# Rework of the embedding feed in a raw-Bass DLRM tower: two one-hot-selected tables instead of four, a gather slot shared by neighbouring units, hot tables loaded and split in halves, and hot rows kept as separate high and low parts

A Trainium2 kernel in raw Bass, reviewed for correctness before it was run.

## The reference

~~~python
import numpy as np
import jax
import jax.numpy as jnp
def _softmax(x, axis=-1):
    return jax.nn.softmax(x, axis=axis)
def _gelu(x):
    return jax.nn.gelu(x, approximate=True)
def _silu(x):
    return jax.nn.silu(x)
def _sigmoid(x):
    return jax.nn.sigmoid(x)
def _layernorm(x, axis=-1, eps=1e-05):
    m = jnp.mean(x, axis=axis, keepdims=True)
    v = jnp.var(x, axis=axis, keepdims=True)
    return (x - m) / jnp.sqrt(v + eps)
def _scatter_add(tgt, idx, src, axis=0):
    return tgt.at[idx].add(src)
def _segment_sum(src, seg, n):
    return jax.ops.segment_sum(src, seg, n)
kernel_name = 'mk_dlrm_tower_d1_rec_r8_4d5736'
def setup_inputs(seed: int=0):
    np.random.seed(seed)
    _w = jnp.asarray
    def _rec_inputs():
        import jax
        import jax.numpy as jnp
        _tk = jax.random.key(seed)
        dense_ctx = jax.random.normal(jax.random.fold_in(_tk, 190), (512, 16), jnp.float32)
        ids = jnp.stack([jax.random.randint(jax.random.fold_in(_tk, 200 + f), (512,), 0, v, jnp.int32) for f, v in enumerate([1250, 1000, 1000, 1250, 1250, 1000, 1000, 12500, 1000, 1000, 1250, 12500, 1000, 1000, 1250, 1000, 1250, 1250, 12500, 1000, 1000, 1250, 1250, 1000, 1000, 1000, 12500, 1000, 12500, 1250, 12500, 1250])], axis=1)
        tbl_0 = 0.05 * jax.random.normal(jax.random.fold_in(_tk, 500 + 0), (1250, 256), jnp.float32)
        tbl_1 = 0.05 * jax.random.normal(jax.random.fold_in(_tk, 500 + 1), (1000, 256), jnp.float32)
        tbl_2 = 0.05 * jax.random.normal(jax.random.fold_in(_tk, 500 + 2), (1000, 256), jnp.float32)
        tbl_3 = 0.05 * jax.random.normal(jax.random.fold_in(_tk, 500 + 3), (1250, 256), jnp.float32)
        tbl_4 = 0.05 * jax.random.normal(jax.random.fold_in(_tk, 500 + 4), (1250, 256), jnp.float32)
        tbl_5 = 0.05 * jax.random.normal(jax.random.fold_in(_tk, 500 + 5), (1000, 256), jnp.float32)
        tbl_6 = 0.05 * jax.random.normal(jax.random.fold_in(_tk, 500 + 6), (1000, 256), jnp.float32)
        tbl_7 = 0.05 * jax.random.normal(jax.random.fold_in(_tk, 500 + 7), (12500, 256), jnp.float32)
        tbl_8 = 0.05 * jax.random.normal(jax.random.fold_in(_tk, 500 + 8), (1000, 256), jnp.float32)
        tbl_9 = 0.05 * jax.random.normal(jax.random.fold_in(_tk, 500 + 9), (1000, 256), jnp.float32)
        tbl_10 = 0.05 * jax.random.normal(jax.random.fold_in(_tk, 500 + 10), (1250, 256), jnp.float32)
        tbl_11 = 0.05 * jax.random.normal(jax.random.fold_in(_tk, 500 + 11), (12500, 256), jnp.float32)
        tbl_12 = 0.05 * jax.random.normal(jax.random.fold_in(_tk, 500 + 12), (1000, 256), jnp.float32)
        tbl_13 = 0.05 * jax.random.normal(jax.random.fold_in(_tk, 500 + 13), (1000, 256), jnp.float32)
        tbl_14 = 0.05 * jax.random.normal(jax.random.fold_in(_tk, 500 + 14), (1250, 256), jnp.float32)
        tbl_15 = 0.05 * jax.random.normal(jax.random.fold_in(_tk, 500 + 15), (1000, 256), jnp.float32)
        tbl_16 = 0.05 * jax.random.normal(jax.random.fold_in(_tk, 500 + 16), (1250, 256), jnp.float32)
        tbl_17 = 0.05 * jax.random.normal(jax.random.fold_in(_tk, 500 + 17), (1250, 256), jnp.float32)
        tbl_18 = 0.05 * jax.random.normal(jax.random.fold_in(_tk, 500 + 18), (12500, 256), jnp.float32)
        tbl_19 = 0.05 * jax.random.normal(jax.random.fold_in(_tk, 500 + 19), (1000, 256), jnp.float32)
        tbl_20 = 0.05 * jax.random.normal(jax.random.fold_in(_tk, 500 + 20), (1000, 256), jnp.float32)
        tbl_21 = 0.05 * jax.random.normal(jax.random.fold_in(_tk, 500 + 21), (1250, 256), jnp.float32)
        tbl_22 = 0.05 * jax.random.normal(jax.random.fold_in(_tk, 500 + 22), (1250, 256), jnp.float32)
        tbl_23 = 0.05 * jax.random.normal(jax.random.fold_in(_tk, 500 + 23), (1000, 256), jnp.float32)
        tbl_24 = 0.05 * jax.random.normal(jax.random.fold_in(_tk, 500 + 24), (1000, 256), jnp.float32)
        tbl_25 = 0.05 * jax.random.normal(jax.random.fold_in(_tk, 500 + 25), (1000, 256), jnp.float32)
        tbl_26 = 0.05 * jax.random.normal(jax.random.fold_in(_tk, 500 + 26), (12500, 256), jnp.float32)
        tbl_27 = 0.05 * jax.random.normal(jax.random.fold_in(_tk, 500 + 27), (1000, 256), jnp.float32)
        tbl_28 = 0.05 * jax.random.normal(jax.random.fold_in(_tk, 500 + 28), (12500, 256), jnp.float32)
        tbl_29 = 0.05 * jax.random.normal(jax.random.fold_in(_tk, 500 + 29), (1250, 256), jnp.float32)
        tbl_30 = 0.05 * jax.random.normal(jax.random.fold_in(_tk, 500 + 30), (12500, 256), jnp.float32)
        tbl_31 = 0.05 * jax.random.normal(jax.random.fold_in(_tk, 500 + 31), (1250, 256), jnp.float32)
        _rk = jax.random.fold_in(_tk, 7)
        W_top1 = 0.0441942 * jax.random.normal(jax.random.fold_in(_tk, 801), (512, 512), jnp.float32)
        W_top2 = 0.0441942 * jax.random.normal(jax.random.fold_in(_tk, 802), (512, 256), jnp.float32)
        W_top3 = 0.0625 * jax.random.normal(jax.random.fold_in(_tk, 803), (256, 1), jnp.float32)
        b_top1 = jnp.zeros((512,), jnp.float32)
        b_top2 = jnp.zeros((256,), jnp.float32)
        return (dense_ctx, ids, tbl_0, tbl_1, tbl_2, tbl_3, tbl_4, tbl_5, tbl_6, tbl_7, tbl_8, tbl_9, tbl_10, tbl_11, tbl_12, tbl_13, tbl_14, tbl_15, tbl_16, tbl_17, tbl_18, tbl_19, tbl_20, tbl_21, tbl_22, tbl_23, tbl_24, tbl_25, tbl_26, tbl_27, tbl_28, tbl_29, tbl_30, tbl_31, W_top1, b_top1, W_top2, b_top2, W_top3)
    dense_ctx, ids, tbl_0, tbl_1, tbl_2, tbl_3, tbl_4, tbl_5, tbl_6, tbl_7, tbl_8, tbl_9, tbl_10, tbl_11, tbl_12, tbl_13, tbl_14, tbl_15, tbl_16, tbl_17, tbl_18, tbl_19, tbl_20, tbl_21, tbl_22, tbl_23, tbl_24, tbl_25, tbl_26, tbl_27, tbl_28, tbl_29, tbl_30, tbl_31, W_top1, b_top1, W_top2, b_top2, W_top3 = _rec_inputs()
    def _L0_rec_setup():
        import jax, jax.numpy as jnp
        import numpy as np
        B, N, D = (1024, 32, 256)
        key = jax.random.key(seed)
        x = jax.random.normal(key, (B, N, D), dtype=jnp.float32)
        return {'x': x}
    _L0_rec_all = _L0_rec_setup()
    _L0_rec_in = {k: v for k, v in _L0_rec_all.items() if k in ()}
    del _L0_rec_all
    return {'dense_ctx': dense_ctx, 'ids': ids, 'tbl_0': tbl_0, 'tbl_1': tbl_1, 'tbl_2': tbl_2, 'tbl_3': tbl_3, 'tbl_4': tbl_4, 'tbl_5': tbl_5, 'tbl_6': tbl_6, 'tbl_7': tbl_7, 'tbl_8': tbl_8, 'tbl_9': tbl_9, 'tbl_10': tbl_10, 'tbl_11': tbl_11, 'tbl_12': tbl_12, 'tbl_13': tbl_13, 'tbl_14': tbl_14, 'tbl_15': tbl_15, 'tbl_16': tbl_16, 'tbl_17': tbl_17, 'tbl_18': tbl_18, 'tbl_19': tbl_19, 'tbl_20': tbl_20, 'tbl_21': tbl_21, 'tbl_22': tbl_22, 'tbl_23': tbl_23, 'tbl_24': tbl_24, 'tbl_25': tbl_25, 'tbl_26': tbl_26, 'tbl_27': tbl_27, 'tbl_28': tbl_28, 'tbl_29': tbl_29, 'tbl_30': tbl_30, 'tbl_31': tbl_31, 'W_top1': W_top1, 'b_top1': b_top1, 'W_top2': W_top2, 'b_top2': b_top2, 'W_top3': W_top3}
def reference(dense_ctx, ids, tbl_0, tbl_1, tbl_2, tbl_3, tbl_4, tbl_5, tbl_6, tbl_7, tbl_8, tbl_9, tbl_10, tbl_11, tbl_12, tbl_13, tbl_14, tbl_15, tbl_16, tbl_17, tbl_18, tbl_19, tbl_20, tbl_21, tbl_22, tbl_23, tbl_24, tbl_25, tbl_26, tbl_27, tbl_28, tbl_29, tbl_30, tbl_31, W_top1, b_top1, W_top2, b_top2, W_top3):
    import jax
    import jax.numpy as jnp
    def _L0_rec_ref(x):
        import jax, jax.numpy as jnp
        import numpy as np
        B, N, D = (1024, 32, 256)
        b, n, d = x.shape
        iu, ju = jnp.triu_indices(n, k=1)
        dots = jnp.einsum('bnd,bmd->bnm', x, x)
        return dots[:, iu, ju]
    e = jnp.stack([tbl_0[ids[:, 0]], tbl_1[ids[:, 1]], tbl_2[ids[:, 2]], tbl_3[ids[:, 3]], tbl_4[ids[:, 4]], tbl_5[ids[:, 5]], tbl_6[ids[:, 6]], tbl_7[ids[:, 7]], tbl_8[ids[:, 8]], tbl_9[ids[:, 9]], tbl_10[ids[:, 10]], tbl_11[ids[:, 11]], tbl_12[ids[:, 12]], tbl_13[ids[:, 13]], tbl_14[ids[:, 14]], tbl_15[ids[:, 15]], tbl_16[ids[:, 16]], tbl_17[ids[:, 17]], tbl_18[ids[:, 18]], tbl_19[ids[:, 19]], tbl_20[ids[:, 20]], tbl_21[ids[:, 21]], tbl_22[ids[:, 22]], tbl_23[ids[:, 23]], tbl_24[ids[:, 24]], tbl_25[ids[:, 25]], tbl_26[ids[:, 26]], tbl_27[ids[:, 27]], tbl_28[ids[:, 28]], tbl_29[ids[:, 29]], tbl_30[ids[:, 30]], tbl_31[ids[:, 31]]], axis=1)
    z = _L0_rec_ref(e)
    z = z.reshape(z.shape[0], -1)
    h = jnp.concatenate([z, dense_ctx], axis=1)
    h = jnp.maximum(h @ W_top1 + b_top1, 0.0)
    h = jnp.maximum(h @ W_top2 + b_top2, 0.0)
    y = h @ W_top3
    return y
_drawn_inputs = setup_inputs
def setup_inputs(seed=0):
    import zlib
    import numpy as np
    out = dict(_drawn_inputs(seed))
    spreads = {'b_top1': (0.0, 0.1), 'b_top2': (0.0, 0.1)}
    factors = {}
    for name, (base, spread) in spreads.items():
        noise = np.random.default_rng([zlib.crc32(name.encode()), seed]).standard_normal(out[name].shape)
        drawn = base * np.exp(spread * noise) if base else spread * noise
        out[name] = jnp.asarray(drawn.astype(out[name].dtype))
    for name, factor in factors.items():
        out[name] = (out[name] * factor).astype(out[name].dtype)
    return out
~~~

## The kernel before

This version passed the check below.

~~~python
from contextlib import ExitStack
import concourse.bass as bass
from concourse import mybir
P = 128
F = 32
D = 256
B = 512
DENSE = 16
H1, H2 = 512, 256
KD = D // P
FH = 4
HOT_ROWS = 1000
HP, HC = 125, 8
FG = F - FH
UNIT = 32
FS = P // UNIT
GATHERS = FG // FS
PAIRS = (GATHERS + 1) // 2
TILE = 128
TILES = B // TILE
UNITS = TILE // UNIT
EX = P // F
GROUPS = UNIT // EX
QJ = F // EX
N1, N2 = H1 // P, H2 // P
HI, LO = 0, 1
def dlrm_program(nc, tables, hot_tables, row_ids, row_base, hot_ids, hot_row_number, dense_t, identity,
                 w1, w1_dense, b1, w2, b2, w3, y):
    f32, f32r, i32 = mybir.dt.float32, mybir.dt.float32r, mybir.dt.int32
    ACT = mybir.ActivationFunctionType
    ALU = mybir.AluOpType
    with ExitStack() as ctx:
        def sb(name, shape, dt=f32):
            return ctx.enter_context(nc.sbuf_tensor(name, shape, dt))
        def ps(name, shape):
            return ctx.enter_context(nc.psum_tensor(name, shape, f32))
        def sem(name):
            return ctx.enter_context(nc.semaphore(name))
        ids_sb = sb("ids_sb", [P, TILES * UNITS * GATHERS], i32)
        base_sb = sb("base_sb", [P, TILES * UNITS * GATHERS], i32)
        row_idx = sb("row_idx", [P, TILES * UNITS * GATHERS], i32)
        tile_idx = sb("tile_idx", [P, UNITS * GATHERS], i32)
        hot_ids_sb = sb("hot_ids_sb", [HP, FH, B], i32)
        hot_row_sb = sb("hot_row_sb", [HP, HC])
        one_hot = sb("one_hot", [HP, 2, HC, B], f32r)
        hot_table = sb("hot_table", [HP, 2, 2, HC, D], f32r)
        hot_t = sb("hot_t", [P, KD, B, FH])
        ident = sb("ident", [P, P])
        emb = sb("emb", [P, UNITS * GATHERS, D])
        emb_t = sb("emb_t", [P, 2, 2, KD, UNIT, F], f32r)
        feat = sb("feat", [P, QJ, B])
        dense_sb = sb("dense_sb", [DENSE, B])
        w1_sb = sb("w1_sb", [P, QJ, H1])
        w1_dense_sb = sb("w1_dense_sb", [DENSE, H1])
        w2_sb = sb("w2_sb", [P, N1, H2])
        w3_sb = sb("w3_sb", [P, N2])
        b1_sb = sb("b1_sb", [P, N1])
        b2_sb = sb("b2_sb", [P, N2])
        h1 = sb("h1", [P, N1, TILE])
        h2 = sb("h2", [P, N2, TILE])
        y_sb = sb("y_sb", [1, B])
        def staged(f):
            half = QJ // 2
            return w1_sb[0:HP, (f % 2) * half:(f % 2 + 1) * half, :].rearrange("p a b -> p (a b)")
        tr_ps = [ps(f"tr_ps{i}", [P, KD, UNIT, 2 * FS]) for i in range(2)]
        dots_ps = ps("dots_ps", [P, GROUPS, 2, P])
        top_ps = [ps(f"top_ps{i}", [P, 4, TILE]) for i in range(2)]
        def hot_ps(f, c):
            bank = (f * KD + c) % (GROUPS // 2)
            return dots_ps[:, 2 * bank:2 * bank + 2, :, :].rearrange("p g a e -> p (g a e)")
        ids_loaded = sem("ids_loaded")
        hot_ids_loaded = sem("hot_ids_loaded")
        table_loaded = [sem(f"table_loaded{f}") for f in range(FH)]
        ident_loaded = sem("ident_loaded")
        weights_loaded = sem("weights_loaded")
        idx_based = sem("idx_based")
        idx_ready = sem("idx_ready")
        units_begun = sem("units_begun")
        gathered = [[sem(f"gathered{u}_{p}") for p in range(PAIRS)] for u in range(UNITS)]
        one_hot_ready = sem("one_hot_ready")
        hi_split = sem("hi_split")
        lo_split = sem("lo_split")
        hot_done = sem("hot_done")
        hot_copied = sem("hot_copied")
        transposed = sem("transposed")
        pair_hi = sem("pair_hi")
        pair_lo = sem("pair_lo")
        hot_hi = sem("hot_hi")
        hot_lo = sem("hot_lo")
        dots_done = sem("dots_done")
        hi_lo_out = sem("hi_lo_out")
        extracted = sem("extracted")
        l1_done = sem("l1_done")
        h1_ready = sem("h1_ready")
        l2_done = sem("l2_done")
        h2_ready = sem("h2_ready")
        l3_done = sem("l3_done")
        y_ready = sem("y_ready")
        y_stored = sem("y_stored")
        WEIGHT_LOADS = 7
        block = ctx.enter_context(nc.Block())
        @block.sync
        def _(sp):
            sp.dma_start(ids_sb[:], row_ids).then_inc(ids_loaded, 16)
            sp.dma_start(base_sb[:], row_base).then_inc(ids_loaded, 16)
            for f in range(FH):
                if f >= 2:
                    sp.wait_ge(lo_split, f - 1)
                sp.dma_start(staged(f), hot_tables[f].rearrange("(p c) d -> p (c d)", c=HC),
                             ).then_inc(table_loaded[f], 16)
                if f == 0:
                    sp.dma_start(hot_ids_sb[:].rearrange("p f e -> p (f e)"), hot_ids.partition_broadcast(HP)).then_inc(hot_ids_loaded, 16)
                    sp.dma_start(hot_row_sb[:], hot_row_number).then_inc(hot_ids_loaded, 16)
                    sp.dma_start(ident[:], identity).then_inc(ident_loaded, 16)
            sp.dma_start(dense_sb[:], dense_t).then_inc(weights_loaded, 16)
            sp.dma_start(w1_dense_sb[:], w1_dense).then_inc(weights_loaded, 16)
            sp.dma_start(w2_sb[:], w2).then_inc(weights_loaded, 16)
            sp.dma_start(w3_sb[:], w3).then_inc(weights_loaded, 16)
            sp.dma_start(b1_sb[:], b1).then_inc(weights_loaded, 16)
            sp.dma_start(b2_sb[:], b2).then_inc(weights_loaded, 16)
            sp.wait_ge(lo_split, FH)
            sp.dma_start(w1_sb[:], w1).then_inc(weights_loaded, 16)
            sp.wait_ge(y_ready, TILES)
            sp.dma_start(y, y_sb[:]).then_inc(y_stored, 16)
            sp.wait_ge(y_stored, 16)
        @block.gpsimd
        def _(pool):
            def gather_tile(t, ring_used):
                for u in range(UNITS):
                    pool.wait_ge(idx_ready, t * UNITS + u + 1)
                    if ring_used:
                        pool.wait_ge(transposed, ((t - 1) * UNITS + u + 1) * PAIRS)
                    pool.sem_inc(units_begun, 1)
                    for s in range(GATHERS):
                        slot = u * GATHERS + s
                        nc.gpsimd.indirect_dma_start(
                            emb[:, slot, :], None, tables,
                            bass.IndirectOffsetOnAxis(tile_idx[:, slot:slot + 1], 0),
                        ).then_inc(gathered[u][s // 2], 16)
            gather_tile(0, False)
            with pool.Fori(1, TILES) as t:
                gather_tile(t, True)
        @block.tensor
        def _(pe):
            def select_hot(f):
                pe.wait_ge(one_hot_ready, f + 1)
                pe.wait_ge(lo_split, f + 1)
                for c in range(KD):
                    if f >= 2:
                        pe.wait_ge(hot_copied, (f - 2) * KD + c + 1)
                    for part in (HI, LO):
                        for k in range(HC):
                            last = nc.tensor.matmul(hot_ps(f, c), hot_table[:, f % 2, part, k, c * P:(c + 1) * P],
                                                    one_hot[:, f % 2, k, :], start=(part == HI and k == 0),
                                                    stop=(part == LO and k == HC - 1))
                    last.then_inc(hot_done, 1)
            def transpose_pair(t, u, p, ps_used=True):
                slots = [s for s in (2 * p, 2 * p + 1) if s < GATHERS]
                pe.wait_ge(gathered[u][p], 16 * len(slots) * (t + 1))
                if ps_used:
                    pe.wait_ge(pair_lo, (t * UNITS + u) * PAIRS + p - 1)
                for s in slots:
                    for c in range(KD):
                        last = nc.tensor.transpose(tr_ps[p % 2][:, c, :, (s % 2) * FS:(s % 2 + 1) * FS],
                                                   emb[:, u * GATHERS + s, c * P:(c + 1) * P], ident[:])
                last.then_inc(transposed, 1)
            def products(n, u, ps_used=True):
                pe.wait_ge(pair_lo, (n + 1) * PAIRS)
                pe.wait_ge(hot_lo, n + 1)
                if ps_used:
                    pe.wait_ge(extracted, n)
                for g in range(GROUPS):
                    for c in range(KD):
                        group = emb_t[:, u % 2, :, c, g * EX:(g + 1) * EX, :].rearrange("p a e f -> p a (e f)")
                        last = nc.tensor.matmul(dots_ps[:, g, :, :], group[:, HI, :], group,
                                                start=(c == 0), stop=(c == KD - 1))
                last.then_inc(dots_done, 1)
            def layer1(t, m):
                if m == 0:
                    pe.wait_ge(extracted, (t + 1) * UNITS)
                if m >= 2:
                    pe.wait_ge(h1_ready, t * N1 + m - 1)
                out = top_ps[m % 2][:, m // 2, :]
                for j in range(QJ):
                    nc.tensor.matmul(out, w1_sb[:, j, m * P:(m + 1) * P], feat[:, j, bass.ds(t * TILE, TILE)],
                                     start=(j == 0), stop=False)
                last = nc.tensor.matmul(out, w1_dense_sb[:, m * P:(m + 1) * P], dense_sb[:, bass.ds(t * TILE, TILE)],
                                        start=False, stop=True)
                last.then_inc(l1_done, 1)
            def layer2(t):
                pe.wait_ge(h1_ready, (t + 1) * N1)
                for m in range(N2):
                    for k in range(N1):
                        last = nc.tensor.matmul(top_ps[m % 2][:, 2, :], w2_sb[:, k, m * P:(m + 1) * P],
                                                h1[:, k, :], start=(k == 0), stop=(k == N1 - 1))
                    last.then_inc(l2_done, 1)
            def layer3(t):
                pe.wait_ge(h2_ready, (t + 1) * N2)
                for k in range(N2):
                    last = nc.tensor.matmul(top_ps[0][0:1, 3, :], w3_sb[:, k:k + 1], h2[:, k, :],
                                            start=(k == 0), stop=(k == N2 - 1))
                last.then_inc(l3_done, 1)
            def first_tile():
                for u in range(2):
                    for p in range(PAIRS):
                        transpose_pair(0, u, p, u > 0 or p >= 2)
                        if p % 2 == 1:
                            select_hot(2 * u + p // 2)
                products(0, 0, False)
                for u in range(2, UNITS):
                    transpose_pair(0, u, 0)
                    transpose_pair(0, u, 1)
                    products(u - 1, u - 1)
                    transpose_pair(0, u, 2)
                    transpose_pair(0, u, 3)
            def tile(t):
                for u in range(UNITS):
                    transpose_pair(t, u, 0)
                    transpose_pair(t, u, 1)
                    if u == 1:
                        layer1(t - 1, 0)
                    if u == 2:
                        layer1(t - 1, 2)
                    if u == 3:
                        layer2(t - 1)
                    products(t * UNITS + u - 1, (u - 1) % UNITS)
                    transpose_pair(t, u, 2)
                    transpose_pair(t, u, 3)
                    if u == 1:
                        layer1(t - 1, 1)
                    if u == 2:
                        layer1(t - 1, 3)
                    if u == 3:
                        layer3(t - 1)
            pe.wait_ge(ident_loaded, 16)
            first_tile()
            pe.wait_ge(weights_loaded, WEIGHT_LOADS * 16)
            with pe.Fori(1, TILES) as t:
                tile(t)
            products(TILES * UNITS - 1, UNITS - 1)
            for m in range(N1):
                layer1(TILES - 1, m)
            layer2(TILES - 1)
            layer3(TILES - 1)
        def blocks_out(part, t, u, e):
            for q in range(EX):
                src = dots_ps[e * F:(e + 1) * F, :, part, e * F + q * QJ:e * F + (q + 1) * QJ]
                dst = feat[q * F:(q + 1) * F, :, bass.ds(t * TILE + u * UNIT, UNIT)]
                yield dst.rearrange("i j (g e) -> i g j e", e=EX)[:, :, :, e], src
        def pair_view(part, u, p):
            f0, f1 = 2 * p * FS, min((2 * p + 2) * FS, FG)
            return emb_t[:, u % 2, part, :, :, f0:f1].rearrange("p c e f -> p (c e) f")
        def pair_ps(p):
            width = min(2 * FS, FG - 2 * p * FS)
            return tr_ps[p % 2][:, :, :, 0:width].rearrange("p c e f -> p (c e) f")
        def hot_view(part, u):
            return emb_t[:, u % 2, part, :, :, FG:F]
        def hot_unit(t, u):
            return hot_t[:, :, bass.ds(t * TILE + u * UNIT, UNIT), :]
        @block.scalar
        def _(act):
            def split_table(f):
                act.wait_ge(table_loaded[f], 16)
                if f >= 2:
                    act.wait_ge(hot_done, (f - 1) * KD)
                nc.scalar.copy(hot_table[:, f % 2, HI, :, :].rearrange("p k d -> p (k d)"),
                               staged(f)).then_inc(hi_split, 1)
            def copy_hot(f):
                for c in range(KD):
                    act.wait_ge(hot_done, f * KD + c + 1)
                    nc.scalar.copy(hot_t[:, c, :, f], hot_ps(f, c)).then_inc(hot_copied, 1)
            def hi_pair(t, u, p):
                act.wait_ge(transposed, (t * UNITS + u) * PAIRS + p + 1)
                nc.scalar.copy(pair_view(HI, u, p), pair_ps(p)).then_inc(pair_hi, 1)
            def hi_hot(t, u):
                nc.scalar.copy(hot_view(HI, u), hot_unit(t, u)).then_inc(hot_hi, 1)
            def extract(n, t, u):
                act.wait_ge(dots_done, n + 1)
                for e in range(EX):
                    for dst, src in blocks_out(LO, t, u, e):
                        last = nc.scalar.copy(dst, src)
                    last.then_inc(hi_lo_out, 1)
            def relu1(t, m):
                act.wait_ge(l1_done, t * N1 + m + 1)
                nc.scalar.activation(h1[:, m, :], top_ps[m % 2][:, m // 2, :], ACT.Relu,
                                     bias=b1_sb[:, m:m + 1]).then_inc(h1_ready, 1)
            def relu2(t):
                for m in range(N2):
                    act.wait_ge(l2_done, t * N2 + m + 1)
                    nc.scalar.activation(h2[:, m, :], top_ps[m % 2][:, 2, :], ACT.Relu,
                                         bias=b2_sb[:, m:m + 1]).then_inc(h2_ready, 1)
            def copy_y(t):
                act.wait_ge(l3_done, t + 1)
                nc.scalar.copy(y_sb[:, bass.ds(t * TILE, TILE)], top_ps[0][0:1, 3, :]).then_inc(y_ready, 1)
            def first_tile():
                split_table(0)
                split_table(1)
                for f in range(FH):
                    u, p = f // 2, 2 * (f % 2)
                    hi_pair(0, u, p)
                    hi_pair(0, u, p + 1)
                    copy_hot(f)
                    if f + 2 < FH:
                        split_table(f + 2)
                act.wait_ge(hot_copied, FH * KD)
                hi_hot(0, 0)
                hi_hot(0, 1)
                extract(0, 0, 0)
                for u in range(2, UNITS):
                    unit(0, u, None)
            def unit(t, u, top):
                hi_pair(t, u, 0)
                hi_pair(t, u, 1)
                hi_hot(t, u)
                if top and u == 1:
                    relu1(t - 1, 0)
                if top and u == 2:
                    relu1(t - 1, 2)
                if top and u == 3:
                    relu2(t - 1)
                hi_pair(t, u, 2)
                hi_pair(t, u, 3)
                extract(t * UNITS + u - 1, t if u > 0 else t - 1, (u - 1) % UNITS)
                if top and u == 1:
                    relu1(t - 1, 1)
                if top and u == 2:
                    relu1(t - 1, 3)
                if top and u == 3:
                    copy_y(t - 1)
            first_tile()
            act.wait_ge(weights_loaded, WEIGHT_LOADS * 16)
            with act.Fori(1, TILES) as t:
                for u in range(UNITS):
                    unit(t, u, True)
            extract(TILES * UNITS - 1, TILES - 1, UNITS - 1)
            for m in range(N1):
                relu1(TILES - 1, m)
            relu2(TILES - 1)
            copy_y(TILES - 1)
        @block.vector
        def _(dve):
            def refill_indices(t, u):
                part = slice(u * GATHERS, (u + 1) * GATHERS)
                nc.vector.tensor_copy(tile_idx[:, part],
                                      row_idx[:, bass.ds((t * UNITS + u) * GATHERS, GATHERS)]).then_inc(idx_ready, 1)
            def build_one_hot(f):
                if f >= 2:
                    dve.wait_ge(hot_done, (f - 1) * KD)
                for k in range(HC):
                    last = nc.vector.tensor_scalar(one_hot[:, f % 2, k, :], hot_ids_sb[:, f, :],
                                                   hot_row_sb[:, k:k + 1], None, ALU.is_equal)
                last.then_inc(one_hot_ready, 1)
            def split_table(f):
                dve.wait_ge(hi_split, f + 1)
                hi, rest = (hot_table[:, f % 2, part, :, :].rearrange("p k d -> p (k d)") for part in (HI, LO))
                nc.vector.tensor_tensor(rest, staged(f), hi.bitcast(f32), ALU.subtract).then_inc(lo_split, 1)
            def lo_pair(t, u, p):
                dve.wait_ge(pair_hi, (t * UNITS + u) * PAIRS + p + 1)
                nc.vector.tensor_tensor(pair_view(LO, u, p), pair_ps(p), pair_view(HI, u, p).bitcast(f32),
                                        ALU.subtract).then_inc(pair_lo, 1)
            def lo_hot(t, u):
                dve.wait_ge(hot_hi, t * UNITS + u + 1)
                nc.vector.tensor_tensor(hot_view(LO, u), hot_unit(t, u), hot_view(HI, u).bitcast(f32),
                                        ALU.subtract).then_inc(hot_lo, 1)
            def extract(n, t, u):
                for e in range(EX):
                    dve.wait_ge(hi_lo_out, n * EX + e + 1)
                    for dst, src in blocks_out(HI, t, u, e):
                        last = nc.vector.scalar_tensor_tensor(out=dst, in0=src, scalar=0.5, in1=dst,
                                                              op0=ALU.mult, op1=ALU.add)
                last.then_inc(extracted, 1)
            def unit(t, u, more):
                lo_pair(t, u, 0)
                lo_pair(t, u, 1)
                lo_hot(t, u)
                lo_pair(t, u, 2)
                lo_pair(t, u, 3)
                if more:
                    refill_indices(t + 1, u)
                extract(t * UNITS + u - 1, t if u > 0 else t - 1, (u - 1) % UNITS)
            def first_tile():
                build_one_hot(0)
                split_table(0)
                build_one_hot(1)
                split_table(1)
                for f in range(FH):
                    u, p = f // 2, 2 * (f % 2)
                    lo_pair(0, u, p)
                    lo_pair(0, u, p + 1)
                    if f % 2 == 1:
                        refill_indices(1, u)
                    if f + 2 < FH:
                        build_one_hot(f + 2)
                        split_table(f + 2)
                lo_hot(0, 0)
                lo_hot(0, 1)
                extract(0, 0, 0)
                for u in range(2, UNITS):
                    unit(0, u, True)
            dve.wait_ge(ids_loaded, 32)
            nc.vector.tensor_tensor(row_idx[:], ids_sb[:], base_sb[:], ALU.add).then_inc(idx_based, 1)
            dve.wait_ge(idx_based, 1)
            for u in range(UNITS):
                refill_indices(0, u)
            dve.wait_ge(hot_ids_loaded, 32)
            first_tile()
            with dve.Fori(1, TILES - 1) as t:
                for u in range(UNITS):
                    unit(t, u, True)
            for u in range(UNITS):
                unit(TILES - 1, u, False)
            extract(TILES * UNITS - 1, TILES - 1, UNITS - 1)
def kernel(**inputs):
    import numpy as np
    import concourse.bacc as bacc
    from concourse.bass_utils import run_bass_kernel_spmd
    tables = [np.asarray(inputs[f"tbl_{f}"]) for f in range(F)]
    hot = [f for f in range(F) if tables[f].shape[0] == HOT_ROWS][:FH]
    gathered = [f for f in range(F) if f not in hot]
    order = gathered + hot
    ids = np.asarray(inputs["ids"])
    row_ids = ids[:, gathered].reshape(TILES * UNITS, UNIT, GATHERS, FS).transpose(1, 3, 0, 2).reshape(P, -1)
    starts = np.cumsum([0] + [tables[f].shape[0] for f in gathered[:-1]]).astype(np.int32)
    row_base = np.broadcast_to(starts.reshape(GATHERS, FS).T[None, :, None, :], (UNIT, FS, TILES * UNITS, GATHERS))
    w_top1 = np.asarray(inputs["W_top1"])
    pairs = F * (F - 1) // 2
    slot = np.argsort(order)
    w1 = np.zeros((EX, F, QJ, H1), w_top1.dtype)
    for a, b in (np.triu_indices(F, k=1), np.triu_indices(F, k=1)[::-1]):
        w1[slot[b] // QJ, slot[a], slot[b] % QJ] = w_top1[:pairs]
    def chunks(w, n):
        return np.asarray(w).reshape(n, P, -1).transpose(1, 0, 2)
    arrays = {
        "tables": np.concatenate([tables[f] for f in gathered], axis=0),
        "row_ids": row_ids,
        "row_base": row_base.reshape(P, -1),
        "hot_ids": ids[:, hot].T.reshape(-1),
        "hot_row_number": np.arange(HOT_ROWS, dtype=np.float32).reshape(HP, HC),
        "dense_t": np.asarray(inputs["dense_ctx"]).T,
        "identity": np.eye(P, dtype=np.float32),
        "w1": w1.reshape(P, QJ, H1),
        "w1_dense": w_top1[pairs:],
        "b1": chunks(inputs["b_top1"], N1)[:, :, 0],
        "w2": chunks(inputs["W_top2"], N1),
        "b2": chunks(inputs["b_top2"], N2)[:, :, 0],
        "w3": chunks(inputs["W_top3"], N2)[:, :, 0],
    }
    arrays.update({f"hot_table{i}": tables[f] for i, f in enumerate(hot)})
    arrays = {name: np.ascontiguousarray(a) for name, a in arrays.items()}
    nc = bacc.Bacc("TRN2", target_bir_lowering=False, num_devices=1)
    aps = {name: nc.dram_tensor(name, a.shape, mybir.dt.from_np(a.dtype), kind="ExternalInput").ap()
           for name, a in arrays.items()}
    hot_tables = [aps.pop(f"hot_table{i}") for i in range(FH)]
    y = nc.dram_tensor("y", (1, B), mybir.dt.float32, kind="ExternalOutput").ap()
    dlrm_program(nc, hot_tables=hot_tables, y=y, **aps)
    result = run_bass_kernel_spmd(nc, [arrays], core_ids=[0])
    return result.results[0]["y"].reshape(B, 1)
~~~

## The change

The kernel now selects only two of the 1000-row tables by one-hot matmul and gathers the other thirty features by indirect DMA. Thirty features do not divide by four, so every even unit issues an eighth gather that carries the last two features for itself and for the next odd unit. The hot tables arrive and are split in halves, so that loading, splitting and selection overlap. The high and low parts accumulate in separate PSUM banks and stay split in `hot_t`, so later units only copy them.

~~~diff
--- before.py
+++ after.py
@@ -7,19 +7,24 @@
 B = 512
 DENSE = 16
 H1, H2 = 512, 256
 KD = D // P
-FH = 4
+FH = 2
 HOT_ROWS = 1000
 HP, HC = 125, 8
+HH = HC // 2
 FG = F - FH
 UNIT = 32
 FS = P // UNIT
-GATHERS = FG // FS
-PAIRS = (GATHERS + 1) // 2
+FULL = FG // FS
+FX = FG % FS
+GATHERS = (FULL + 1, FULL)
+PAIRS = (FULL + 1) // 2
 TILE = 128
 TILES = B // TILE
 UNITS = TILE // UNIT
+FIRST = [u // 2 * sum(GATHERS) + u % 2 * GATHERS[0] for u in range(UNITS)]
+TG = UNITS // 2 * sum(GATHERS)
 EX = P // F
 GROUPS = UNIT // EX
 QJ = F // EX
 N1, N2 = H1 // P, H2 // P
@@ -35,19 +40,19 @@
         def ps(name, shape):
             return ctx.enter_context(nc.psum_tensor(name, shape, f32))
         def sem(name):
             return ctx.enter_context(nc.semaphore(name))
-        ids_sb = sb("ids_sb", [P, TILES * UNITS * GATHERS], i32)
-        base_sb = sb("base_sb", [P, TILES * UNITS * GATHERS], i32)
-        row_idx = sb("row_idx", [P, TILES * UNITS * GATHERS], i32)
-        tile_idx = sb("tile_idx", [P, UNITS * GATHERS], i32)
+        ids_sb = sb("ids_sb", [P, TILES * TG], i32)
+        base_sb = sb("base_sb", [P, TILES * TG], i32)
+        row_idx = sb("row_idx", [P, TILES * TG], i32)
+        tile_idx = sb("tile_idx", [P, TG], i32)
         hot_ids_sb = sb("hot_ids_sb", [HP, FH, B], i32)
         hot_row_sb = sb("hot_row_sb", [HP, HC])
-        one_hot = sb("one_hot", [HP, 2, HC, B], f32r)
-        hot_table = sb("hot_table", [HP, 2, 2, HC, D], f32r)
-        hot_t = sb("hot_t", [P, KD, B, FH])
+        one_hot = sb("one_hot", [HP, FH, HC, B], f32r)
+        hot_table = sb("hot_table", [HP, FH, 2, HC, D], f32r)
+        hot_t = sb("hot_t", [P, 2, TILES * UNITS, KD, UNIT, FH], f32r)
         ident = sb("ident", [P, P])
-        emb = sb("emb", [P, UNITS * GATHERS, D])
+        emb = sb("emb", [P, TG, D])
         emb_t = sb("emb_t", [P, 2, 2, KD, UNIT, F], f32r)
         feat = sb("feat", [P, QJ, B])
         dense_sb = sb("dense_sb", [DENSE, B])
         w1_sb = sb("w1_sb", [P, QJ, H1])
@@ -58,17 +63,18 @@
         b2_sb = sb("b2_sb", [P, N2])
         h1 = sb("h1", [P, N1, TILE])
         h2 = sb("h2", [P, N2, TILE])
         y_sb = sb("y_sb", [1, B])
-        def staged(f):
-            half = QJ // 2
-            return w1_sb[0:HP, (f % 2) * half:(f % 2 + 1) * half, :].rearrange("p a b -> p (a b)")
+        def staged(f, half):
+            words = HH * D
+            place = w1_sb[0:HP, :, :].rearrange("p a b -> p (a b)")
+            return place[:, (2 * f + half) * words:(2 * f + half + 1) * words]
         tr_ps = [ps(f"tr_ps{i}", [P, KD, UNIT, 2 * FS]) for i in range(2)]
         dots_ps = ps("dots_ps", [P, GROUPS, 2, P])
         top_ps = [ps(f"top_ps{i}", [P, 4, TILE]) for i in range(2)]
-        def hot_ps(f, c):
-            bank = (f * KD + c) % (GROUPS // 2)
-            return dots_ps[:, 2 * bank:2 * bank + 2, :, :].rearrange("p g a e -> p (g a e)")
+        def hot_ps(c, part):
+            bank = c * 2 + part
+            return dots_ps[:, 2 * bank:2 * bank + 2, :, :].rearrange("p g a x -> p (g a x)")
         ids_loaded = sem("ids_loaded")
         hot_ids_loaded = sem("hot_ids_loaded")
         table_loaded = [sem(f"table_loaded{f}") for f in range(FH)]
         ident_loaded = sem("ident_loaded")
@@ -80,14 +86,14 @@
         one_hot_ready = sem("one_hot_ready")
         hi_split = sem("hi_split")
         lo_split = sem("lo_split")
         hot_done = sem("hot_done")
-        hot_copied = sem("hot_copied")
+        hot_hi_copied = sem("hot_hi_copied")
+        hot_lo_copied = sem("hot_lo_copied")
         transposed = sem("transposed")
         pair_hi = sem("pair_hi")
         pair_lo = sem("pair_lo")
-        hot_hi = sem("hot_hi")
-        hot_lo = sem("hot_lo")
+        hot_in = sem("hot_in")
         dots_done = sem("dots_done")
         hi_lo_out = sem("hi_lo_out")
         extracted = sem("extracted")
         l1_done = sem("l1_done")
@@ -102,24 +108,23 @@
         @block.sync
         def _(sp):
             sp.dma_start(ids_sb[:], row_ids).then_inc(ids_loaded, 16)
             sp.dma_start(base_sb[:], row_base).then_inc(ids_loaded, 16)
+            sp.dma_start(ident[:], identity).then_inc(ident_loaded, 16)
+            sp.dma_start(hot_ids_sb[:].rearrange("p f e -> p (f e)"),
+                         hot_ids.partition_broadcast(HP)).then_inc(hot_ids_loaded, 16)
+            sp.dma_start(hot_row_sb[:], hot_row_number).then_inc(hot_ids_loaded, 16)
             for f in range(FH):
-                if f >= 2:
-                    sp.wait_ge(lo_split, f - 1)
-                sp.dma_start(staged(f), hot_tables[f].rearrange("(p c) d -> p (c d)", c=HC),
-                             ).then_inc(table_loaded[f], 16)
-                if f == 0:
-                    sp.dma_start(hot_ids_sb[:].rearrange("p f e -> p (f e)"), hot_ids.partition_broadcast(HP)).then_inc(hot_ids_loaded, 16)
-                    sp.dma_start(hot_row_sb[:], hot_row_number).then_inc(hot_ids_loaded, 16)
-                    sp.dma_start(ident[:], identity).then_inc(ident_loaded, 16)
+                table = hot_tables[f].rearrange("(p h k) d -> h p (k d)", h=2, k=HH)
+                for half in range(2):
+                    sp.dma_start(staged(f, half), table[half]).then_inc(table_loaded[f], 16)
             sp.dma_start(dense_sb[:], dense_t).then_inc(weights_loaded, 16)
             sp.dma_start(w1_dense_sb[:], w1_dense).then_inc(weights_loaded, 16)
             sp.dma_start(w2_sb[:], w2).then_inc(weights_loaded, 16)
             sp.dma_start(w3_sb[:], w3).then_inc(weights_loaded, 16)
             sp.dma_start(b1_sb[:], b1).then_inc(weights_loaded, 16)
             sp.dma_start(b2_sb[:], b2).then_inc(weights_loaded, 16)
-            sp.wait_ge(lo_split, FH)
+            sp.wait_ge(lo_split, 2 * FH)
             sp.dma_start(w1_sb[:], w1).then_inc(weights_loaded, 16)
             sp.wait_ge(y_ready, TILES)
             sp.dma_start(y, y_sb[:]).then_inc(y_stored, 16)
             sp.wait_ge(y_stored, 16)
@@ -130,10 +135,10 @@
                     pool.wait_ge(idx_ready, t * UNITS + u + 1)
                     if ring_used:
                         pool.wait_ge(transposed, ((t - 1) * UNITS + u + 1) * PAIRS)
                     pool.sem_inc(units_begun, 1)
-                    for s in range(GATHERS):
-                        slot = u * GATHERS + s
+                    for s in range(GATHERS[u % 2]):
+                        slot = FIRST[u] + s
                         nc.gpsimd.indirect_dma_start(
                             emb[:, slot, :], None, tables,
                             bass.IndirectOffsetOnAxis(tile_idx[:, slot:slot + 1], 0),
                         ).then_inc(gathered[u][s // 2], 16)
@@ -143,31 +148,33 @@
         @block.tensor
         def _(pe):
             def select_hot(f):
                 pe.wait_ge(one_hot_ready, f + 1)
-                pe.wait_ge(lo_split, f + 1)
-                for c in range(KD):
-                    if f >= 2:
-                        pe.wait_ge(hot_copied, (f - 2) * KD + c + 1)
-                    for part in (HI, LO):
-                        for k in range(HC):
-                            last = nc.tensor.matmul(hot_ps(f, c), hot_table[:, f % 2, part, k, c * P:(c + 1) * P],
-                                                    one_hot[:, f % 2, k, :], start=(part == HI and k == 0),
-                                                    stop=(part == LO and k == HC - 1))
-                    last.then_inc(hot_done, 1)
+                for half in range(2):
+                    pe.wait_ge(lo_split, 2 * f + half + 1)
+                    for c in range(KD):
+                        if f > 0 and half == 0:
+                            pe.wait_ge(hot_hi_copied, (f - 1) * KD + c + 1)
+                            pe.wait_ge(hot_lo_copied, (f - 1) * KD + c + 1)
+                        for part in (HI, LO):
+                            for k in range(half * HH, (half + 1) * HH):
+                                last = nc.tensor.matmul(hot_ps(c, part), hot_table[:, f, part, k, c * P:(c + 1) * P],
+                                                        one_hot[:, f, k, :], start=(k == 0), stop=(k == HC - 1))
+                        if half == 1:
+                            last.then_inc(hot_done, 1)
             def transpose_pair(t, u, p, ps_used=True):
-                slots = [s for s in (2 * p, 2 * p + 1) if s < GATHERS]
+                slots = [s for s in (2 * p, 2 * p + 1) if s < GATHERS[u % 2]]
                 pe.wait_ge(gathered[u][p], 16 * len(slots) * (t + 1))
                 if ps_used:
                     pe.wait_ge(pair_lo, (t * UNITS + u) * PAIRS + p - 1)
                 for s in slots:
                     for c in range(KD):
                         last = nc.tensor.transpose(tr_ps[p % 2][:, c, :, (s % 2) * FS:(s % 2 + 1) * FS],
-                                                   emb[:, u * GATHERS + s, c * P:(c + 1) * P], ident[:])
+                                                   emb[:, FIRST[u] + s, c * P:(c + 1) * P], ident[:])
                 last.then_inc(transposed, 1)
             def products(n, u, ps_used=True):
                 pe.wait_ge(pair_lo, (n + 1) * PAIRS)
-                pe.wait_ge(hot_lo, n + 1)
+                pe.wait_ge(hot_in, n + 1)
                 if ps_used:
                     pe.wait_ge(extracted, n)
                 for g in range(GROUPS):
                     for c in range(KD):
@@ -200,13 +207,16 @@
                     last = nc.tensor.matmul(top_ps[0][0:1, 3, :], w3_sb[:, k:k + 1], h2[:, k, :],
                                             start=(k == 0), stop=(k == N2 - 1))
                 last.then_inc(l3_done, 1)
             def first_tile():
-                for u in range(2):
-                    for p in range(PAIRS):
-                        transpose_pair(0, u, p, u > 0 or p >= 2)
-                        if p % 2 == 1:
-                            select_hot(2 * u + p // 2)
+                for p in range(PAIRS):
+                    transpose_pair(0, 0, p, p >= 2)
+                select_hot(0)
+                transpose_pair(0, 1, 0)
+                transpose_pair(0, 1, 1)
+                select_hot(1)
+                transpose_pair(0, 1, 2)
+                transpose_pair(0, 1, 3)
                 products(0, 0, False)
                 for u in range(2, UNITS):
                     transpose_pair(0, u, 0)
                     transpose_pair(0, u, 1)
@@ -246,35 +256,42 @@
             for q in range(EX):
                 src = dots_ps[e * F:(e + 1) * F, :, part, e * F + q * QJ:e * F + (q + 1) * QJ]
                 dst = feat[q * F:(q + 1) * F, :, bass.ds(t * TILE + u * UNIT, UNIT)]
                 yield dst.rearrange("i j (g e) -> i g j e", e=EX)[:, :, :, e], src
-        def pair_view(part, u, p):
-            f0, f1 = 2 * p * FS, min((2 * p + 2) * FS, FG)
-            return emb_t[:, u % 2, part, :, :, f0:f1].rearrange("p c e f -> p (c e) f")
-        def pair_ps(p):
-            width = min(2 * FS, FG - 2 * p * FS)
-            return tr_ps[p % 2][:, :, :, 0:width].rearrange("p c e f -> p (c e) f")
-        def hot_view(part, u):
-            return emb_t[:, u % 2, part, :, :, FG:F]
-        def hot_unit(t, u):
-            return hot_t[:, :, bass.ds(t * TILE + u * UNIT, UNIT), :]
+        def pair_copies(part, u, p):
+            def place(unit, f0, f1):
+                return emb_t[:, unit, part, :, :, f0:f1].rearrange("p c e f -> p (c e) f")
+            def rows(s0, s1):
+                return tr_ps[p % 2][:, :, :, s0:s1].rearrange("p c e f -> p (c e) f")
+            f0 = 2 * p * FS
+            if p < PAIRS - 1:
+                return [(place(u % 2, f0, f0 + 2 * FS), rows(0, 2 * FS))]
+            if u % 2 == 1:
+                return [(place(1, f0, f0 + FS), rows(0, FS))]
+            return [(place(0, f0, FG), rows(0, FS + FX)), (place(1, FG - FX, FG), rows(FS + FX, 2 * FS))]
         @block.scalar
         def _(act):
             def split_table(f):
-                act.wait_ge(table_loaded[f], 16)
-                if f >= 2:
-                    act.wait_ge(hot_done, (f - 1) * KD)
-                nc.scalar.copy(hot_table[:, f % 2, HI, :, :].rearrange("p k d -> p (k d)"),
-                               staged(f)).then_inc(hi_split, 1)
+                for half in range(2):
+                    act.wait_ge(table_loaded[f], 16 * (half + 1))
+                    part = hot_table[:, f, HI, half * HH:(half + 1) * HH, :]
+                    nc.scalar.copy(part.rearrange("p k d -> p (k d)"), staged(f, half)).then_inc(hi_split, 1)
             def copy_hot(f):
                 for c in range(KD):
                     act.wait_ge(hot_done, f * KD + c + 1)
-                    nc.scalar.copy(hot_t[:, c, :, f], hot_ps(f, c)).then_inc(hot_copied, 1)
+                    nc.scalar.copy(hot_t[:, HI, :, c, :, f],
+                                   hot_ps(c, HI).rearrange("p (u e) -> p u e", e=UNIT)).then_inc(hot_hi_copied, 1)
             def hi_pair(t, u, p):
                 act.wait_ge(transposed, (t * UNITS + u) * PAIRS + p + 1)
-                nc.scalar.copy(pair_view(HI, u, p), pair_ps(p)).then_inc(pair_hi, 1)
-            def hi_hot(t, u):
-                nc.scalar.copy(hot_view(HI, u), hot_unit(t, u)).then_inc(hot_hi, 1)
+                for dst, src in pair_copies(HI, u, p):
+                    last = nc.scalar.copy(dst, src)
+                last.then_inc(pair_hi, 1)
+            def copy_hot_in(t, u):
+                for part in (HI, LO):
+                    src = hot_t[:, part, t * UNITS + u, :, :, :] if isinstance(t, int) else \
+                        hot_t[:, part, bass.ds(t * UNITS + u, 1), :, :, :].rearrange("p a c e f -> p (a c) e f")
+                    last = nc.scalar.copy(emb_t[:, u % 2, part, :, :, FG:F], src)
+                last.then_inc(hot_in, 1)
             def extract(n, t, u):
                 act.wait_ge(dots_done, n + 1)
                 for e in range(EX):
                     for dst, src in blocks_out(LO, t, u, e):
@@ -292,27 +309,31 @@
             def copy_y(t):
                 act.wait_ge(l3_done, t + 1)
                 nc.scalar.copy(y_sb[:, bass.ds(t * TILE, TILE)], top_ps[0][0:1, 3, :]).then_inc(y_ready, 1)
             def first_tile():
+                hi_pair(0, 0, 0)
+                hi_pair(0, 0, 1)
                 split_table(0)
+                hi_pair(0, 0, 2)
+                hi_pair(0, 0, 3)
                 split_table(1)
-                for f in range(FH):
-                    u, p = f // 2, 2 * (f % 2)
-                    hi_pair(0, u, p)
-                    hi_pair(0, u, p + 1)
-                    copy_hot(f)
-                    if f + 2 < FH:
-                        split_table(f + 2)
-                act.wait_ge(hot_copied, FH * KD)
-                hi_hot(0, 0)
-                hi_hot(0, 1)
+                hi_pair(0, 1, 0)
+                hi_pair(0, 1, 1)
+                copy_hot(0)
+                hi_pair(0, 1, 2)
+                hi_pair(0, 1, 3)
+                copy_hot(1)
+                act.wait_ge(hot_hi_copied, FH * KD)
+                act.wait_ge(hot_lo_copied, FH * KD)
+                copy_hot_in(0, 0)
+                copy_hot_in(0, 1)
                 extract(0, 0, 0)
                 for u in range(2, UNITS):
                     unit(0, u, None)
             def unit(t, u, top):
                 hi_pair(t, u, 0)
                 hi_pair(t, u, 1)
-                hi_hot(t, u)
+                copy_hot_in(t, u)
                 if top and u == 1:
                     relu1(t - 1, 0)
                 if top and u == 2:
                     relu1(t - 1, 2)
@@ -339,30 +360,34 @@
             copy_y(TILES - 1)
         @block.vector
         def _(dve):
             def refill_indices(t, u):
-                part = slice(u * GATHERS, (u + 1) * GATHERS)
-                nc.vector.tensor_copy(tile_idx[:, part],
-                                      row_idx[:, bass.ds((t * UNITS + u) * GATHERS, GATHERS)]).then_inc(idx_ready, 1)
+                n = GATHERS[u % 2]
+                nc.vector.tensor_copy(tile_idx[:, FIRST[u]:FIRST[u] + n],
+                                      row_idx[:, bass.ds(t * TG + FIRST[u], n)]).then_inc(idx_ready, 1)
             def build_one_hot(f):
-                if f >= 2:
-                    dve.wait_ge(hot_done, (f - 1) * KD)
                 for k in range(HC):
-                    last = nc.vector.tensor_scalar(one_hot[:, f % 2, k, :], hot_ids_sb[:, f, :],
+                    last = nc.vector.tensor_scalar(one_hot[:, f, k, :], hot_ids_sb[:, f, :],
                                                    hot_row_sb[:, k:k + 1], None, ALU.is_equal)
                 last.then_inc(one_hot_ready, 1)
             def split_table(f):
-                dve.wait_ge(hi_split, f + 1)
-                hi, rest = (hot_table[:, f % 2, part, :, :].rearrange("p k d -> p (k d)") for part in (HI, LO))
-                nc.vector.tensor_tensor(rest, staged(f), hi.bitcast(f32), ALU.subtract).then_inc(lo_split, 1)
+                for half in range(2):
+                    dve.wait_ge(hi_split, 2 * f + half + 1)
+                    hi, rest = (hot_table[:, f, part, half * HH:(half + 1) * HH, :].rearrange("p k d -> p (k d)")
+                                for part in (HI, LO))
+                    nc.vector.tensor_tensor(rest, staged(f, half), hi.bitcast(f32),
+                                            ALU.subtract).then_inc(lo_split, 1)
+            def copy_hot(f):
+                for c in range(KD):
+                    dve.wait_ge(hot_done, f * KD + c + 1)
+                    nc.vector.tensor_copy(hot_t[:, LO, :, c, :, f],
+                                          hot_ps(c, LO).rearrange("p (u e) -> p u e", e=UNIT),
+                                          ).then_inc(hot_lo_copied, 1)
             def lo_pair(t, u, p):
                 dve.wait_ge(pair_hi, (t * UNITS + u) * PAIRS + p + 1)
-                nc.vector.tensor_tensor(pair_view(LO, u, p), pair_ps(p), pair_view(HI, u, p).bitcast(f32),
-                                        ALU.subtract).then_inc(pair_lo, 1)
-            def lo_hot(t, u):
-                dve.wait_ge(hot_hi, t * UNITS + u + 1)
-                nc.vector.tensor_tensor(hot_view(LO, u), hot_unit(t, u), hot_view(HI, u).bitcast(f32),
-                                        ALU.subtract).then_inc(hot_lo, 1)
+                for (dst, src), (hi, _) in zip(pair_copies(LO, u, p), pair_copies(HI, u, p)):
+                    last = nc.vector.tensor_tensor(dst, src, hi.bitcast(f32), ALU.subtract)
+                last.then_inc(pair_lo, 1)
             def extract(n, t, u):
                 for e in range(EX):
                     dve.wait_ge(hi_lo_out, n * EX + e + 1)
                     for dst, src in blocks_out(HI, t, u, e):
@@ -371,30 +396,29 @@
                 last.then_inc(extracted, 1)
             def unit(t, u, more):
                 lo_pair(t, u, 0)
                 lo_pair(t, u, 1)
-                lo_hot(t, u)
                 lo_pair(t, u, 2)
                 lo_pair(t, u, 3)
                 if more:
                     refill_indices(t + 1, u)
                 extract(t * UNITS + u - 1, t if u > 0 else t - 1, (u - 1) % UNITS)
             def first_tile():
-                build_one_hot(0)
+                lo_pair(0, 0, 0)
+                lo_pair(0, 0, 1)
                 split_table(0)
                 build_one_hot(1)
+                lo_pair(0, 0, 2)
+                lo_pair(0, 0, 3)
+                refill_indices(1, 0)
                 split_table(1)
-                for f in range(FH):
-                    u, p = f // 2, 2 * (f % 2)
-                    lo_pair(0, u, p)
-                    lo_pair(0, u, p + 1)
-                    if f % 2 == 1:
-                        refill_indices(1, u)
-                    if f + 2 < FH:
-                        build_one_hot(f + 2)
-                        split_table(f + 2)
-                lo_hot(0, 0)
-                lo_hot(0, 1)
+                lo_pair(0, 1, 0)
+                lo_pair(0, 1, 1)
+                copy_hot(0)
+                lo_pair(0, 1, 2)
+                lo_pair(0, 1, 3)
+                refill_indices(1, 1)
+                copy_hot(1)
                 extract(0, 0, 0)
                 for u in range(2, UNITS):
                     unit(0, u, True)
             dve.wait_ge(ids_loaded, 32)
@@ -402,8 +426,9 @@
             dve.wait_ge(idx_based, 1)
             for u in range(UNITS):
                 refill_indices(0, u)
             dve.wait_ge(hot_ids_loaded, 32)
+            build_one_hot(0)
             first_tile()
             with dve.Fori(1, TILES - 1) as t:
                 for u in range(UNITS):
                     unit(t, u, True)
@@ -418,11 +443,19 @@
     hot = [f for f in range(F) if tables[f].shape[0] == HOT_ROWS][:FH]
     gathered = [f for f in range(F) if f not in hot]
     order = gathered + hot
     ids = np.asarray(inputs["ids"])
-    row_ids = ids[:, gathered].reshape(TILES * UNITS, UNIT, GATHERS, FS).transpose(1, 3, 0, 2).reshape(P, -1)
     starts = np.cumsum([0] + [tables[f].shape[0] for f in gathered[:-1]]).astype(np.int32)
-    row_base = np.broadcast_to(starts.reshape(GATHERS, FS).T[None, :, None, :], (UNIT, FS, TILES * UNITS, GATHERS))
+    slots, examples = np.zeros((2, P, TILES * TG), np.int64)
+    for n in range(TILES * UNITS):
+        first = n // UNITS * TG + FIRST[n % UNITS]
+        e = n * UNIT + np.arange(UNIT)
+        for s in range(FULL):
+            slots[:, first + s] = np.tile(s * FS + np.arange(FS), UNIT)
+            examples[:, first + s] = np.repeat(e, FS)
+        if n % 2 == 0:
+            slots[:, first + FULL] = np.tile(FULL * FS + np.arange(FX), 2 * UNIT)
+            examples[:, first + FULL] = np.repeat(np.stack([e, e + UNIT], axis=1).reshape(-1), FX)
     w_top1 = np.asarray(inputs["W_top1"])
     pairs = F * (F - 1) // 2
     slot = np.argsort(order)
     w1 = np.zeros((EX, F, QJ, H1), w_top1.dtype)
@@ -431,10 +464,10 @@
     def chunks(w, n):
         return np.asarray(w).reshape(n, P, -1).transpose(1, 0, 2)
     arrays = {
         "tables": np.concatenate([tables[f] for f in gathered], axis=0),
-        "row_ids": row_ids,
-        "row_base": row_base.reshape(P, -1),
+        "row_ids": ids[:, gathered][examples, slots],
+        "row_base": starts[slots],
         "hot_ids": ids[:, hot].T.reshape(-1),
         "hot_row_number": np.arange(HOT_ROWS, dtype=np.float32).reshape(HP, HC),
         "dense_t": np.asarray(inputs["dense_ctx"]).T,
         "identity": np.eye(P, dtype=np.float32),
~~~

## The check

The check is the build for the chip, then a run in the instruction-level simulator with its race detector on. The run must end, and the outputs must be finite and agree with the reference within bounds. The ways it can end:

A. it passes
B. a data race: two accesses to the same memory (SBUF, PSUM or DRAM) that nothing orders, a PSUM bank conflict among them
C. a semaphore race: a wait that different increments can meet, or an increment or clear that is not ordered with a wait and can change what the wait sees
D. deadlock or hang: instructions wait on each other for ever, whether the build finds the cycle, the simulator stops, or the run times out
E. NaN or inf turns up in an output or on the way
F. wrong values: finite, but they differ from the reference by more than the check allows
G. a read of memory that was never written or still holds another tile's data, or an access out of bounds
H. the build refuses the kernel: no space, an operand or instruction that the hardware rules do not allow, or a check of the builder such as low-precision accumulation
I. the chip stops the program with an error

## The review, before the run

**Constants.** `FG=30`, `FULL=7`, `FX=2`, `GATHERS=(8,7)`, `PAIRS=4`, `FIRST=[0,8,15,23]`, `TG=30`. SBUF comes to about 193 KiB per partition, under the roughly 208 KiB usable. PSUM is 2 + 4 + 2 banks.

**Least trusted: `table_loaded[f]`.**
- SP issues both halves back to back: `sp.dma_start(staged(f, half), table[half]).then_inc(table_loaded[f], 16)`. Nothing waits between them.
- ScalarE then does `act.wait_ge(table_loaded[f], 16 * (half + 1))`. For half 0 it waits for 16 on a semaphore that will receive 32 from two DMAs in flight.
- Either DMA's increments can meet that wait. The Trainium skill ("DMA: Bandwidth & Descriptors") says completion is not FIFO per issuing engine and that each in-flight slot needs its own semaphore.
- By that page's rule, 125 partitions give k = 5. Each DMA therefore posts 11 at once, and two DMAs give 22 ≥ 16 before any data need have landed.
- `nc.scalar.copy(part.rearrange("p k d -> p (k d)"), staged(f, half))` could then read an unlanded half 0, and VectorE's subtraction inherits the fault through `hi_split`.
- Every other semaphore shared by DMAs is waited on at its full count: `ids_loaded` 32, `hot_ids_loaded` 32, `weights_loaded` 112, and `gathered[u][p]` at `16 * len(slots) * (t + 1)`. The old code had one DMA per `table_loaded[f]`. This is the only partial wait.
- The half-1 wait, for 32, is sound.

**Shared gather slot.**
- On the host, slot 7 of an even unit holds rows 4i+{0,1} for example i and rows 4i+{2,3} for example i+32, features 28 and 29.
- After the transpose, `rows(0, FS + FX)` fills features 24..29 of `emb_t` half 0. `rows(FS + FX, 2 * FS)` fills 28..29 of half 1.
- Odd units add 24..27 from slot 6, and `copy_hot_in` adds 30..31, so all 32 columns are written.

**Early write into `emb_t` half 1.** At even unit n, pair 3 writes columns that products(n-1) reads. TensorE issues products(n-1) before `transpose_pair(t, u, 2)` and `(t, u, 3)`. ScalarE's wait on `transposed` for pair 3 therefore follows those matmuls, and VectorE follows ScalarE through `pair_hi`. The old code already used TensorE order this way for `h1`.

**Concurrent writers of the LO part.** ScalarE writes columns 30:32 while VectorE writes below 30. The bytes are disjoint, and `feat` already had interleaved writers that passed.

**Transpose banks.** `pair_lo` rises once per pair, even where two subtractions run. The wait for `(t * UNITS + u) * PAIRS + p - 1` still frees the right bank.

**Hot PSUM.** `hot_ps(c, part)` puts four accumulation groups in four different banks, so `start=(k == 0)` clears only its own. Table 1 waits for both `hot_hi_copied` and `hot_lo_copied` of the same c. ScalarE and VectorE read different banks. `products(0, 0, False)` waits for `hot_in`, which follows all eight copies.

**Index tiles.** `refill_indices(t + 1, u)` follows all four `lo_pair` calls of unit u, so the gathers reading that range have finished. `idx_ready` rises in unit order.

**`w1_sb` staging.** Four 1024-word pieces fill 4096 words without overlap, and the final load waits for `lo_split` 4.

**Deadlock.** In the first tile, `select_hot(0)` needs only `one_hot_ready` 1 and `lo_split` 2, both reachable after unit 0's first pairs. `select_hot(1)` needs the copies of table 0. ScalarE and VectorE reach those after pairs (0,1,0) and (0,1,1), which TensorE transposed earlier. No cycle found.

**Numerics and dtypes.** A one-hot product returns the rounded high and low parts, so keeping them separate should not lose precision. ScalarE now reads float32r from `hot_t` without a bitcast, which is a small build doubt. The dynamic `bass.ds(t * UNITS + u, 1)` slice gives the same [P, 2, 32, 2] shape as the static branch.

Chances: A 0.25, B 0.07, C 0.56, D 0.02, E 0.01, F 0.03, G 0.02, H 0.03, I 0.01.

Forecast: C.

## The result

The version failed with a semaphore race.

~~~text
SemaphoreRace: Activation (I-946) waits for semaphore $102 table_loaded0 >= 16, which can be met by SP (I-57) (incremented it to 16) and also by SP (I-58) (incremented it to 32): on hardware the wait may pass after either.
~~~

## The repair

A later version passed the same check. Against the failing version:

~~~diff
--- before.py
+++ after.py
@@ -76,7 +76,7 @@
             return dots_ps[:, 2 * bank:2 * bank + 2, :, :].rearrange("p g a x -> p (g a x)")
         ids_loaded = sem("ids_loaded")
         hot_ids_loaded = sem("hot_ids_loaded")
-        table_loaded = [sem(f"table_loaded{f}") for f in range(FH)]
+        table_loaded = [[sem(f"table_loaded{f}_{half}") for half in range(2)] for f in range(FH)]
         ident_loaded = sem("ident_loaded")
         weights_loaded = sem("weights_loaded")
         idx_based = sem("idx_based")
@@ -116,7 +116,7 @@
             for f in range(FH):
                 table = hot_tables[f].rearrange("(p h k) d -> h p (k d)", h=2, k=HH)
                 for half in range(2):
-                    sp.dma_start(staged(f, half), table[half]).then_inc(table_loaded[f], 16)
+                    sp.dma_start(staged(f, half), table[half]).then_inc(table_loaded[f][half], 16)
             sp.dma_start(dense_sb[:], dense_t).then_inc(weights_loaded, 16)
             sp.dma_start(w1_dense_sb[:], w1_dense).then_inc(weights_loaded, 16)
             sp.dma_start(w2_sb[:], w2).then_inc(weights_loaded, 16)
@@ -272,7 +272,7 @@
         def _(act):
             def split_table(f):
                 for half in range(2):
-                    act.wait_ge(table_loaded[f], 16 * (half + 1))
+                    act.wait_ge(table_loaded[f][half], 16)
                     part = hot_table[:, f, HI, half * HH:(half + 1) * HH, :]
                     nc.scalar.copy(part.rearrange("p k d -> p (k d)"), staged(f, half)).then_inc(hi_split, 1)
             def copy_hot(f):
~~~

## Why

**The fault.** Before the change each `table_loaded[f]` received one DMA, and ScalarE waited for its full 16. The change loads each hot table as two DMAs on the same semaphore:

`for half in range(2):`
`sp.dma_start(staged(f, half), table[half]).then_inc(table_loaded[f], 16)`

SP puts no wait between the two halves. ScalarE's `split_table` then waits once per half:

`act.wait_ge(table_loaded[f], 16 * (half + 1))`

For half 0 the threshold is 16, while the semaphore is due 32 in all. The wait treats the first 16 counts as belonging to the first DMA, but a semaphore does not record whose counts it holds.

**How the message comes about.** The message names `table_loaded0`, so f is 0. SP increments that semaphore only in the two trips of the `half` loop. These are the increments the tool lists: I-57, "incremented it to 16", and I-58, "incremented it to 32". I-946 is ScalarE's wait for 16, which the code makes for half 0. Both DMAs can be in flight when it runs, so the tool reports that "on hardware the wait may pass after either". The wait for 32 needs both full counts and is sound. `table_loaded[1]` has the same pattern, but the tool output shown does not mention it.

**What the wait guards.** Behind it stands `nc.scalar.copy(part.rearrange("p k d -> p (k d)"), staged(f, half)).then_inc(hi_split, 1)`. That copy can read `staged(f, 0)` before its data has landed. VectorE's subtraction is ordered only through `hi_split`, so it has no wait of its own on the load.

**The repair.** It changes three lines, and they belong together.
- The declaration makes one semaphore per table and half.
- The DMA increments `table_loaded[f][half]`.
- ScalarE waits with `act.wait_ge(table_loaded[f][half], 16)`.

Each semaphore now gets exactly one DMA, and its only wait is for the full count. The count of 16 can come only from the load whose bytes the next copy reads. This cures the ordering rather than silencing the check, and half 0 can still be split while half 1 is loading. The repair contains no unrelated line.

A plainer fix would keep one semaphore per table and wait for 32 before splitting either half. It would give up that overlap (not run).

**What had nothing to do with it.** The repair leaves the rest of the change as it was: the shared eighth gather, the four hot PSUM groups, `hot_t` in two parts, `copy_hot_in` and the new first-tile order. The repaired version passed the same check with all of them in place.

**Not settled.** The failing run stopped on the semaphore check. It does not show whether its values would have come out right in the simulator, nor how often a chip would read early.

## On a chip

Yes, it could do harm on a chip: the Trainium skill ("DMA: Bandwidth & Descriptors") reports stale reads measured on trn2 when two DMAs in flight share a semaphore. By its rule for HWDGE, 125 partitions run on five DMA engines, so each load posts 11 counts at once, and two loads could reach 22 before any table data lands. Neither version was run on a chip, so the harm to this kernel is inferred from that page and the code.

## The review in hindsight

The review named the fault and forecast the right letter. The deciding step was comparing the threshold with everything the semaphore is due: "For half 0 it waits for 16 on a semaphore that will receive 32 from two DMAs in flight." It then compared the other DMA semaphores and found that "This is the only partial wait." That comparison separated this wait from the `weights_loaded`, `ids_loaded` and `gathered` waits, which take full counts.

It also rightly called the half-1 wait sound, and its figure of 22 showed why the checker's objection has substance. The one build doubt it raised, ScalarE reading float32r from `hot_t`, is closed by the repaired version, which kept that read and passed.

Its 0.25 for a pass was generous, since no line orders the two loads. The review did not name any such line, so nothing it found stood against the fault.

## What to carry to other kernels

When one DMA is split into several so that work can start early, give each piece its own semaphore, or wait for the full total before touching any piece. A wait for part of what several DMAs in flight add to one semaphore does not say which of them has landed, even when the same engine issued them in order. For each DMA semaphore, add up all the increments, landed or still in flight, that can have been issued by the time of each wait and question any threshold below that sum.
